# Transformer decoder layer: self-attention, cross-attention and a gated expert feed-forward

A Trainium2 kernel in raw Bass, and a series of changes to it. Each change is traced through the code, then its result is given.

The kernel handles the batch in chunks of four 128-token blocks: two chunks are unrolled, a `Fori` loop runs the middle ones, and the last is unrolled again. In each chunk the tensor engine (pe) does the projections, scores and value products of self-attention and of 16-head cross-attention, while the expert steps of the previous chunk are interleaved as `step(n)` calls. act computes exponentials and the high parts of split operands, dve does maxima, normalisation and low parts, pool builds constants, masks the exponentials and fills Vpad, and sp issues the DMAs. The PSUM tensors pT0, pT1, pS, pO, pG, pY and pH are reused throughout. Order between engines, and within one engine where it matters, comes from explicit semaphore counts, most of which grow with the chunk, block, unit or step index.

## The inputs

The reference program's inputs, by name, type and shape:

~~~text
x: float32 [32, 128, 128]
ctx_1024: float32 [32, 128, 128]
L0_attn_W_query: float32 [128, 128]
L0_attn_W_key: float32 [128, 128]
L0_attn_W_value: float32 [128, 128]
L0_xattn_w_q: float32 [128, 128]
L0_xattn_b_q: float32 [128]
L0_xattn_w_k: float32 [128, 128]
L0_xattn_b_k: float32 [128]
L0_xattn_w_v: float32 [128, 128]
L0_xattn_b_v: float32 [128]
L0_xattn_w_o: float32 [128, 128]
L0_xattn_b_o: float32 [128]
L0_ffn_gate_w: float32 [8, 128]
L0_ffn_w1: float32 [8, 128, 512]
L0_ffn_b1: float32 [8, 512]
L0_ffn_w2: float32 [8, 512, 128]
L0_ffn_b2: float32 [8, 128]
~~~

## The kernel

This version passes the check below. Parts that the changes do not touch are left out, as marked.

~~~python
from contextlib import ExitStack
import concourse.bass as bass
from concourse import mybir
F32 = mybir.dt.float32
F32R = mybir.dt.float32r
BF16 = mybir.dt.bfloat16
U32 = mybir.dt.uint32
ALU = mybir.AluOpType
ACT = mybir.ActivationFunctionType
AX_X = mybir.AxisListType.X
P = 128
NB = 4
TOK = NB * P
HEADS = 16
DH = P // HEADS
GROUPS = 4
HPG = HEADS // GROUPS
UNITS = NB * GROUPS
EXPERTS = 8
KF = 4
STEPS = EXPERTS * KF
RING = 3
LAG = 2
AHEAD = 5
MASKED = -1e30
EPS = 1e-5
SECOND_BANK = (1, 3)
W_STEPS = tuple(range(5, 13)) + tuple(range(20, 28))
NORM_UNIT = 1
A_STEPS = 15
def wait(eng, sem, value):
    if not isinstance(value, int) or value > 0:
        eng.wait_ge(sem, value)
def before(p, n, ring):
    return STEPS * p + max(n - ring + 1, 0)
def decoder_layer(nc, x, ctx_in, Wq_s, Wk_s, Wv_s, w_q, b_q, w_k, b_k, w_v, b_v, w_o, b_o,
                  gate_w, w1, b1, w2, b2, out):
    B = x.shape[0]
    CHUNKS = B // NB
    SCALE_S = float(P) ** -0.5
    SCALE_X = float(DH) ** -0.5
# ... lines 42 to 44 left out
    with ExitStack() as stack:
        def sb(name, shape, dt=F32):
            return stack.enter_context(nc.sbuf_tensor(name, shape, dt))
        def sem(name):
            return stack.enter_context(nc.semaphore(name))
# ... lines 50 to 75 left out
        X = sb("X", [P, 2, NB, P])
        C = sb("C", [P, NB, P])
# ... lines 78 to 82 left out
        PT = sb("PT", [P, 2, TOK])
# ... lines 84 to 102 left out
        OT = sb("OT", [P, P])
# ... lines 104 to 132 left out
        def pb(name):
            return stack.enter_context(nc.psum_tensor(name, [P, TOK], F32))
# ... lines 135 to 168 left out
        def wait_apart(eng, sem, value):
            if not isinstance(value, int):
                value = eng.to_reg(value)
                eng.wait_ge(selected, 1)
            wait(eng, sem, value)
        def X_of(c):
            return X[:, bass.ds(c % 2, 1), :, :].rearrange("p a b d -> p (a b) d")
        def cols_of(t, b):
            return t[:, b * P:(b + 1) * P]
        def tiles(t):
            return t[:, :].rearrange("p (b n) -> p b n", b=NB)
        @block.sync
        def _(sp):
            sp.dma_start(X[:, 0, :, :], x_v[0]).then_inc(x_in, 16)
# ... lines 183 to 193 left out
            sp.dma_start(C[:, :, :], ctx_v[0]).then_inc(c_in, 16)
            sp.wait_ge(cast_done, 1)
            sp.wait_ge(aqk_ps, 1)
            sp.dma_start(w_stage, w1.rearrange("e h f -> h e f")).then_inc(w1_in, 16)
            def spread(bd, st, slot, b, done):
                for j in range(HPG):
                    sp.dma_start(bd[32 * j:32 * j + 32, slot, :, j, :].bitcast(F32),
                                 st[32 * j:32 * j + 32, :, b * P:(b + 1) * P].bitcast(F32)).then_inc(done[slot], 16)
            def transfers(c, last, experts):
                if not last:
                    wait_apart(sp, x2_done, NB * c)
# ... lines 205 to 234 left out
            def store(p):
                wait_apart(sp, out_ready, p + 1)
                src = x2[:, bass.ds((p + 1) % 2, 1), :, :].rearrange("p a b d -> p (a b) d")
                sp.dma_start(out_v[bass.ds(p, 1)].rearrange("a p b d -> p (a b) d"), src).then_inc(out_done, 16)
# ... lines 239 to 246 left out
        def _(pool):
            pool.memset(Gb[:, 0, 2 * P:3 * P], 0.0).then_inc(zeroed, 1)
            pool.memset(identf[:, :], 0.0).then_inc(sel_step, 1)
            pool.wait_ge(sel_step, 1)
            pool.affine_select(out=identf[:, :], in_=identf[:, :], compare_op=ALU.not_equal, fill=1.0, base=0,
                               pattern=[[-1, P]], channel_multiplier=1).then_inc(ident_ready, 1)
            pool.memset(maskb[:, :], 0.0)
            pool.memset(head_rows[:, :], 0.0)
# ... lines 255 to 257 left out
            pool.memset(V4[:, :, :], 0.0)
            pool.memset(minus_half[:, :], -0.5)
            for e in range(EXPERTS):
                pool.memset(expert_no[:, e:e + 1], float(e))
            pool.memset(gcol[:, :], 0.0)
            pool.memset(mcol[:, :], 0.0).then_inc(sel_step, 1)
            pool.wait_ge(sel_step, 2)
            pool.affine_select(out=maskb[:, :], in_=maskb[:, :], compare_op=ALU.is_ge, fill=MASKED, base=0,
                               pattern=[[-1, P]], channel_multiplier=1)
            pick = ((PT[:, 0, :], slice(0, 2)), (PT[:, 1, :], slice(2, 4)),
                    (yacc[:, :], slice(0, 4, 2)),
                    (V4[:, :, :].rearrange("p b n -> p (b n)"), slice(1, 4, 2)))
            for t, copies in pick:
                v = t.rearrange("p (h i d) -> p h i d", h=HEADS, d=DH)[:, :, copies, :]
                pool.affine_select(out=v, in_=v, compare_op=ALU.not_equal, fill=1.0, base=0,
                                   pattern=[[-DH, HEADS], [0, 2], [-1, DH]], channel_multiplier=1)
            for base in (0, -HEADS):
                pool.affine_select(out=head_rows[:, :], in_=head_rows[:, :], compare_op=ALU.not_equal, fill=1.0,
                                   base=base, pattern=[[-1, HEADS]], channel_multiplier=1).then_inc(sel_step, 1)
                pool.wait_ge(sel_step, 3 if base == 0 else 4)
            for base in (0, -EXPERTS):
                v = Gb[:, 1, 0:EXPERTS]
                pool.affine_select(out=v, in_=v, compare_op=ALU.not_equal, fill=1.0, base=base,
                                   pattern=[[-1, EXPERTS]], channel_multiplier=1).then_inc(sel_step, 1)
                if base == 0:
                    pool.wait_ge(sel_step, 5)
            pool.wait_ge(sel_step, 6)
            pool.memset(smx[:, :], 0.0).then_inc(selected, 1)
            def power(ve, rs, n):
                return pool.tensor_tensor(rs, ve, minus_half[:, 0:n], ALU.pow)
            def fill_vpad(c, b):
                wait_apart(pool, pv_ps, UNITS * c + GROUPS * (b - 1))
                wait_apart(pool, vx_ready, c + 1)
                w = P + 2 * DH
                for half in range(2):
                    flat = Vpad[:, b % 2, 8 * half:8 * half + 8, :].rearrange("p h n -> p (h n)")
                    vals = V4[:, b, 64 * half:64 * half + 64].rearrange("p (h d) -> p h d", d=DH)
                    pool.tensor_copy(flat[:, 0:7 * w].rearrange("p (h n) -> p h n", n=w)[:, :, 0:DH], vals[:, 0:7, :])
                    ins = pool.tensor_copy(flat[:, 7 * w:7 * w + DH], vals[:, 7, :])
                ins.then_inc(vpad_ready, 1)
            def keep_causal(c, u):
                wait_apart(pool, exp_done, UNITS * c + u + 1)
                v = PT[:, u % 2, :].rearrange("p (h q) -> p h q", h=HPG)
                pool.affine_select(out=v, in_=v, compare_op=ALU.is_ge, fill=0.0, base=0,
                                   pattern=[[0, HPG], [1, P]], channel_multiplier=-1).then_inc(keep_done, 1)
            def expert_step(p, n):
                e, r = divmod(n - 6, KF)
                if r == 0 and 1 <= e < EXPERTS:
                    pool.wait_ge(y_scaled, EXPERTS * p + e + 1)
                    pool.tensor_tensor(yacc[:, :], yacc[:, :], yt[:, :], ALU.add).then_inc(y_added, 1)
                    pool.wait_ge(y_added, (EXPERTS - 1) * p + e)
            def third_power(c, b):
                pool.wait_ge(ve3_done, NB * c + b + 1)
                power(ve3[:, :], rs3[:, :], 1).then_inc(rs3_done, 1)
            def norm_power(i):
                pool.wait_ge(ln_ve, i)
                power(ve1[:, :], rs1[:, :], NB).then_inc(ln_rstd, 1)
            def body(c, last, experts):
                p = c - 1
                def step(n):
                    if experts:
                        expert_step(p, n)
                for n in range(7):
                    step(n)
                norm_power(2 * c + 2)
                if not experts:
                    pool.wait_ge(vpad_init, 2)
                fill_vpad(c, 0)
                fill_vpad(c, 1)
                pool.wait_ge(xn_ready, 2 * c + 2)
                for b in range(NB):
                    ins = pool.tensor_tensor(X_of(c)[:, b, :], X_of(c)[:, b, :], bo[:, :], ALU.add)
                ins.then_inc(x1b_ready, 1)
                for n in range(7, A_STEPS):
                    step(n)
                for u in range(UNITS):
                    b, g = divmod(u, GROUPS)
                    keep_causal(c, u)
                    if g == 1 and 2 <= b + 1 < NB:
                        fill_vpad(c, b + 1)
                    if g == 2 and b >= 1:
                        third_power(c, b - 1)
                    if u == NORM_UNIT + 1 and not last:
                        norm_power(2 * c + 3)
                    step(A_STEPS + u)
                step(31)
                step(32)
                third_power(c, NB - 1)
                step(33)
                step(34)
            norm_power(1)
            pool.memset(Qbd[:, :, :, :, :].bitcast(F32), 0.0).then_inc(bd_zeroed, 1)
            body(0, False, False)
            body(1, False, True)
            with pool.Fori(2, CHUNKS - 1) as c:
                body(c, False, True)
            body(CHUNKS - 1, True, True)
            for n in range(STEPS + 3):
                expert_step(CHUNKS - 1, n)
        @block.scalar
        def _(act):
            def copy(dst, src):
                return act.activation(dst, src, ACT.Copy)
            def expert_step(p, n):
                if n < STEPS:
                    act.wait_ge(up_ps, STEPS * p + n + 1)
                    wait(act, dn_ps, before(p, n, RING))
                    act.activation(h_hi[:, n % RING, :], pH[n % 2][:, :], ACT.Relu, bias=cols[:, B1 + n:B1 + n + 1])
                    wait(act, lo_ready, before(p, n, RING))
                    act.activation(h_full[:, n % RING, :], pH[n % 2][:, :], ACT.Relu,
                                   bias=cols[:, B1 + n:B1 + n + 1]).then_inc(relu_done, 1)
                if n % KF == 3 and n < STEPS:
                    e = n // KF
                    act.wait_ge(gb_ps, EXPERTS * p + e + 1)
                    wait(act, y_scaled, EXPERTS * p + max(e - 1, 0))
                    copy(Gb[:, e % 2, :], pG[:, :]).then_inc(gb_ready, 1)
            def gates_T(p):
                act.wait_ge(gT_ps, p + 1)
                wait(act, gb_ps, EXPERTS * p)
                copy(gT[:, :], pG[:, :]).then_inc(gT_ready, 1)
            def stack_evac(dst, ps, done, c):
                for g in (0, 2):
                    act.wait_ge(ps, GROUPS * c + g + 1)
                    copy(dst[:, g, :], pT0[:, :]).then_inc(done, 1)
                    yield
            def third_T(c, b):
                act.wait_ge(x3T_ps, NB * c + b + 1)
                wait(act, oT_ps, c - 1)
                copy(x3_hi[:, bass.ds(c % 2, 1), b * P:(b + 1) * P].rearrange("p a n -> p (a n)"),
                     pG[:, 0:P]).then_inc(x3hi_ready, 1)
            def first_T(c):
                act.wait_ge(xT_ps, 2 * c + 1)
                copy(xnT[:, :], pT0[:, :]).then_inc(xnT_ready, 1)
            def gates_exp(p):
                act.wait_ge(ex_in_done, p + 1)
                act.activation(ex[:, :, :], ex[:, :, :], ACT.Exp).then_inc(ex_done, 1)
            def weights_hi(n):
                e = n % EXPERTS
                act.wait_ge(w1_in if n < EXPERTS else w2_in, 16)
                dst = w1_hi[:, e] if n < EXPERTS else w2_hi[:, e].rearrange("p k n -> p (k n)")
                copy(dst, w_stage[:, e, :]).then_inc(w_hi, 1)
            def body(c, last, experts):
                p = c - 1
                def step(n):
                    if experts:
                        expert_step(p, n)
                    elif n in W_STEPS:
                        weights_hi(W_STEPS.index(n))
                act.wait_ge(g_ps, c + 1)
                copy(GT, pS[:, :]).then_inc(gt_ready, 1)
                act.wait_ge(k_ps, c + 1)
                wait(act, qst_ps, GROUPS * c)
                act.activation(qk_hi[:, :], pT0[:, :], ACT.Identity, bias=cols[:, BK:BK + 1]).then_inc(qkhi_ready, 1)
                for b in range(NB):
                    act.wait_ge(nmx_ready, c + 1)
                    ins = act.activation(cols_of(Ps, b), cols_of(pS, b), ACT.Exp, bias=nmx[:, b:b + 1],
                                         scale=SCALE_S, accum_out=sden[:, b:b + 1])
                ins.then_inc(p_ready, 1)
                step(0)
                kst = stack_evac(Kst, kst_ps, kst_a, c)
                wait(act, st_ps, UNITS * c)
                next(kst)
                if experts:
                    gates_exp(p)
                step(1)
                next(kst)
                step(2)
                act.wait_ge(pt_ps, c + 1)
                copy(PTs[:, :, :].rearrange("p b n -> p (b n)"), pO[:, :]).then_inc(pts_ready, 1)
                if experts:
                    gates_T(p)
                for n in range(3, 9):
                    step(n)
                act.wait_ge(xT_ps, 2 * c + 2)
                copy(xnT[:, :], pO[:, :]).then_inc(xnT_ready, 1)
                step(9)
                act.wait_ge(q_ps, c + 1)
                act.wait_ge(kst_ps, GROUPS * (c + 1))
# ... lines 436 to 445 left out
                def m_T(b):
                    act.wait_ge(mT_ps, NB * c + b + 1)
                    wait(act, st_ps, UNITS * c + GROUPS * (b - 1))
                    copy(mT[:, b % 2, :], pG_b).then_inc(mT_ready, 1)
                def o_T(b):
                    act.wait_ge(ot_ps, NB * c + b + 1)
                    wait(act, x3T_ps, NB * c + b)
                    copy(OT[:, :], pG[:, 0:P]).then_inc(ot_ready, 1)
                m_T(0)
                for u in range(UNITS):
                    b, g = divmod(u, GROUPS)
                    act.wait_ge(st_ps, UNITS * c + u + 1)
                    wait(act, pv_ps, UNITS * c + u - 1)
                    act.activation(PT[:, u % 2, :], pT[u % 2][:, :], ACT.Exp, scale=SCALE_X).then_inc(exp_done, 1)
                    if g == 0 and b >= 2:
                        third_T(c, b - 2)
                    if g == 1 and b >= 1:
                        o_T(b - 1)
                    if g == 3 and b + 1 < NB:
                        m_T(b + 1)
                    step(A_STEPS + u)
                third_T(c, NB - 2)
                step(31)
                if not last:
                    first_T(c + 1)
                o_T(NB - 1)
                third_T(c, NB - 1)
            act.wait_ge(sel_step, 2)
            act.activation(srden[:, 0:1], minus_half[:, 0:1], ACT.Exp)
            first_T(0)
            act.wait_ge(cast_done, 1)
            body(0, False, False)
            body(1, False, True)
            with act.Fori(2, CHUNKS - 1) as c:
                body(c, False, True)
            body(CHUNKS - 1, True, True)
            gates_exp(CHUNKS - 1)
# ... lines 483 to 486 left out
        def _(dve):
            def norm_stats(src, i):
                for b in range(NB):
                    ins = dve.bn_stats(st1[:, b, :], src[:, b, :])
                ins.then_inc(ln_stat, 1)
                wait_apart(dve, ln_stat, i)
                for b in range(NB):
                    ins = dve.bn_aggr(mv1[:, b, :], st1[:, b, :])
                ins.then_inc(ln_agg, 1)
                dve.wait_ge(ln_agg, i)
                dve.tensor_scalar(ve1[:, :], mv1[:, :, 1], EPS, None, ALU.add).then_inc(ln_ve, 1)
            def norm_apply(src, i, batches=range(NB)):
                dve.wait_ge(ln_rstd, i)
                for b in batches:
                    ins = dve.tensor_scalar(xn[:, b, :], src[:, b, :], mv1[:, b, 0:1], rs1[:, b:b + 1],
                                            ALU.subtract, ALU.mult)
                if b == NB - 1:
                    ins.then_inc(xn_ready, 1)
            def vpad_constants():
                dve.memset(Vpad[:, :, :, :], 0.0).then_inc(vpad_init, 1)
                dve.wait_ge(vpad_init, 1)
                for s in range(2):
                    for h in range(HEADS):
                        c0 = 2 * DH * (h % 8) + DH
                        ins = dve.memset(Vpad[:, s, h, c0:c0 + DH], 1.0)
                ins.then_inc(vpad_init, 1)
            vpad_constants()
            dve.memset(Kbd[:, :, :, :, :].bitcast(F32), 0.0).then_inc(bd_zeroed, 1)
            dve.wait_ge(x_in, 16)
            norm_stats(X_of(0), 1)
            dve.wait_ge(selected, 1)
            dve.tensor_copy(identb[:, :], identf[:, :])
            for t, src in ((q_hi_sel, PT[:, 0, :]), (q_lo_sel, PT[:, 1, :]),
                           (k_hi_sel, yacc[:, :]),
                           (k_lo_sel, V4[:, :, :].rearrange("p b n -> p (b n)"))):
                dve.tensor_copy(t[:, :, :].rearrange("p g n -> p (g n)"), src)
            dve.tensor_copy(expert_rows[:, :], Gb[:, 1, 0:EXPERTS]).then_inc(cast_done, 1)
            dve.wait_ge(setup_T, 1)
            dve.tensor_copy(Gb[:, 1, P:3 * P], pH0[:, 0:2 * P])
            dve.tensor_copy(cols[:, :], pH0[:, 2 * P:2 * P + 64])
            dve.tensor_copy(gw[:, :], pH0[:, 2 * P + GW:2 * P + GW + EXPERTS]).then_inc(setup_cp, 1)
            norm_apply(X_of(0), 1)
            dve.wait_ge(aqk_ps, 1)
            dve.tensor_copy(Aqk[:, :], pH1[:, 0:P]).then_inc(aqk_ready, 1)
            def weights_lo(n):
                e = n % EXPERTS
                hi, lo = (w1_hi[:, e], w1_lo[:, e]) if n < EXPERTS else (
                    t[:, e].rearrange("p k n -> p (k n)") for t in (w2_hi, w2_lo))
                dve.wait_ge(w_hi, n + 1)
                dve.tensor_tensor(lo, w_stage[:, e, :], hi.bitcast(F32), ALU.subtract).then_inc(w_lo, 1)
            def expert_scale(p, e):
                dve.wait_ge(dn_ps, STEPS * p + KF * (e + 1))
                dve.wait_ge(gb_ready, EXPERTS * p + e + 1)
                if e == 0:
                    wait(dve, oT_ps, p)
                else:
                    wait(dve, y_added, (EXPERTS - 1) * p + e - 1)
                dve.scalar_tensor_tensor(out=(yacc if e == 0 else yt)[:, :], in0=pY[:, :],
                                         scalar=cols[:, B2 + e:B2 + e + 1], in1=Gb[:, e % 2, :],
                                         op0=ALU.add, op1=ALU.mult).then_inc(y_scaled, 1)
            def expert_step(p, n):
                e, r = divmod(n - LAG - KF + 1, KF)
                if r == 0 and e >= 0:
                    expert_scale(p, e)
                if n < STEPS:
                    dve.wait_ge(relu_done, STEPS * p + n + 1)
                    wait(dve, dn_ps, before(p, n, RING))
                    dve.tensor_tensor(h_lo[:, n % RING, :], h_full[:, n % RING, :], h_hi[:, n % RING, :].bitcast(F32),
                                      ALU.subtract).then_inc(lo_ready, 1)
            def out_add(p):
                dve.wait_ge(oT_ps, p + 1)
                v = x2[:, bass.ds((p + 1) % 2, 1), :, :].rearrange("p a b d -> p (a b d)")
                dve.tensor_tensor(v, pG[:, :], v, ALU.add).then_inc(out_ready, 1)
            def third_x2(c, b):
                v = x2[:, bass.ds((c + 1) % 2, 1), b, :].rearrange("p a d -> p (a d)")
                dve.wait_ge(wo_ps, NB * c + b + 1)
                dve.wait_ge(x1b_ready, c + 1)
                if b == 0:
                    wait(dve, out_done, 16 * (c - 1))
                dve.tensor_tensor(v, pG[:, 0:P], X_of(c)[:, b, :], ALU.add).then_inc(x2_done, 1)
                wait_apart(dve, x2_done, NB * c + b + 1)
                dve.bn_stats(st3[:, :], v).then_inc(st3_done, 1)
                wait_apart(dve, st3_done, NB * c + b + 1)
                dve.bn_aggr(mv3[:, :], st3[:, :]).then_inc(mv3_done, 1)
                dve.wait_ge(mv3_done, NB * c + b + 1)
                dve.tensor_scalar(ve3[:, :], mv3[:, 1:2], EPS, None, ALU.add).then_inc(ve3_done, 1)
            def third_norm(c, b):
                dve.wait_ge(rs3_done, NB * c + b + 1)
                wait(dve, x3T_ps, NB * c + b)
                v = x2[:, bass.ds((c + 1) % 2, 1), b, :].rearrange("p a d -> p (a d)")
                dve.tensor_scalar(x3n[:, :], v, mv3[:, 0:1], rs3[:, :], ALU.subtract, ALU.mult).then_inc(x3n_ready, 1)
            def third_T(c, b):
                dve.wait_ge(x3T_ps, NB * c + b + 1)
                dve.wait_ge(x3hi_ready, NB * c + b + 1)
                dve.wait_ge(vpad_ready, NB * c + b + 1)
                dve.tensor_copy(x3T[:, b * P:(b + 1) * P], pG[:, 0:P]).then_inc(x3T_ready, 1)
                dve.wait_ge(x3T_ready, NB * c + b + 1)
                hi, lo = (t[:, bass.ds(c % 2, 1), b * P:(b + 1) * P].rearrange("p a n -> p (a n)") for t in (x3_hi, x3_lo))
                dve.tensor_tensor(lo, x3T[:, b * P:(b + 1) * P], hi.bitcast(F32), ALU.subtract).then_inc(x3_ready, 1)
            def gates_softmax(c):
                wait_apart(dve, lg_copied, c + 1)
                for b in range(NB):
                    ins = dve.max(top[:, b, :], lg[:, b, :])
                ins.then_inc(top_done, 1)
                dve.wait_ge(top_done, c + 1)
                dve.tensor_tensor(ex[:, :, :], lg[:, :, :], top[:, :, 0:1].to_broadcast([P, NB, EXPERTS]),
                                  ALU.subtract).then_inc(ex_in_done, 1)
            def gates_top(c):
                for b in range(NB):
                    ins = dve.max_index(topi[:, b, :], top[:, b, :], lg[:, b, :])
                ins.then_inc(topi_done, 1)
                dve.wait_ge(topi_done, c + 1)
                dve.tensor_copy(topf[:, :, :], topi[:, :, :]).then_inc(topf_done, 1)
# ... lines 600 to 606 left out
                dve.wait_ge(ex_done, c + 1)
                dve.tensor_reduce(gden[:, :], ex[:, :, :], AX_X, ALU.add).then_inc(gate_step, 1)
                dve.wait_ge(gate_step, 5 * c + 2)
                dve.reciprocal(grden[:, :], gden[:, :])
# ... lines 611 to 621 left out
            def body(c, last, experts):
                p = c - 1
                def step(n):
                    if experts:
                        expert_step(p, n)
                    elif n in W_STEPS:
                        weights_lo(W_STEPS.index(n))
                dve.wait_ge(cT_ps, c + 1)
                dve.tensor_copy(cT[:, :], pT1[:, :]).then_inc(cT_ready, 1)
                dve.wait_ge(vs_ps, c + 1)
                dve.tensor_copy(Vs[:, :, :].rearrange("p b n -> p (b n)"), pO[:, :]).then_inc(vs_ready, 1)
                def low(ps, bias, i):
                    dve.wait_ge(ps, c + 1)
                    dve.wait_ge(qkhi_ready, i)
                    dve.scalar_tensor_tensor(out=qk_lo[:, :], in0=pT0[:, :], scalar=cols[:, bias:bias + 1],
                                             in1=qk_hi[:, :].bitcast(F32), op0=ALU.add,
                                             op1=ALU.subtract).then_inc(qklo_ready, 1)
                low(k_ps, BK, 2 * c + 1)
                dve.wait_ge(ss_ps, c + 1)
                dve.tensor_reduce(smx[:, :], tiles(pS), AX_X, ALU.max).then_inc(smax_done, 1)
                dve.wait_ge(smax_done, c + 1)
                dve.tensor_scalar(nmx[:, :], smx[:, :], -SCALE_S, None, ALU.mult).then_inc(nmx_ready, 1)
                dve.wait_ge(vx_ps, c + 1)
                wait(dve, lg_ps, c)
                wait(dve, x3_ready, NB * c)
                dve.tensor_tensor(V4[:, :, :], tiles(pT1), bv[:, :].unsqueeze(1).to_broadcast([P, NB, P]),
                                  ALU.add).then_inc(vx_ready, 1)
                if experts:
                    gates_softmax(p)
                def stack(dst, ps, done, g):
                    dve.wait_ge(ps, GROUPS * c + g + 1)
                    dve.tensor_copy(dst[:, g, :], pT1[:, :]).then_inc(done, 1)
                wait(dve, st_ps, UNITS * c)
                step(0)
# ... lines 656 to 660 left out
                dve.wait_ge(p_ready, c + 1)
                dve.reciprocal(srden[:, :], sden[:, :]).then_inc(srden_done, 1)
                step(2)
                step(3)
                dve.wait_ge(srden_done, c + 1)
                dve.wait_ge(pvs_ps, c + 1)
                for b in range(NB):
                    ins = dve.scalar_tensor_tensor(out=X_of(c)[:, b, :], in0=cols_of(pS, b), scalar=srden[:, b:b + 1],
                                                   in1=X_of(c)[:, b, :], op0=ALU.mult, op1=ALU.add)
                ins.then_inc(x1_done, 1)
                step(4)
                wait_apart(dve, x1_done, c + 1)
# ... lines 673 to 684 left out
                def unit_max(t):
# ... lines 686 to 690 left out
                    if g == GROUPS - 1:
                        dve.wait_ge(max_done, UNITS * c + t + 1)
                        wait(dve, mT_ps, NB * c + b)
                        dve.tensor_scalar(mcol[:, 0:HEADS], mx[:, b % 2, :], -1.0, None, ALU.mult).then_inc(m_hi, 1)
                        dve.wait_ge(m_hi, NB * c + b + 1)
                        dve.scalar_tensor_tensor(out=mcol[:, HEADS:2 * HEADS], in0=mx[:, b % 2, :], scalar=-1.0,
                                                 in1=mcol[:, 0:HEADS], op0=ALU.mult,
                                                 op1=ALU.subtract).then_inc(mcol_ready, 1)
                def normalise(b):
                    i = NB * c + b + 1
                    heads = pO[:, 0:2 * P].rearrange("p (h n) -> p h n", h=HEADS)
                    dve.wait_ge(pv_ps, UNITS * c + GROUPS * (b + 1))
                    dve.reciprocal(rden[:, :], heads[:, :, DH]).then_inc(o_rec, 1)
                    dve.wait_ge(o_rec, i)
                    wait(dve, ot_ps, i - 1)
                    dve.tensor_tensor(On[:, :].rearrange("p (h d) -> p h d", h=HEADS), heads[:, :, 0:DH],
                                      rden[:, :].unsqueeze(2).to_broadcast([P, HEADS, DH]),
                                      ALU.mult).then_inc(on_ready, 1)
                unit_max(0)
                step(12)
# ... lines 711 to 759 left out
        def _(pe):
            last_G = [None, None]
            def take_G(reader, count):
                if last_G[0] is not None:
                    wait(pe, *last_G)
                last_G[0], last_G[1] = reader, count
            def up(p, n):
                e, k = divmod(n, KF)
                if n == 0:
                    pe.wait_ge(x3_ready, NB * (p + 1))
                wait(pe, relu_done, before(p, n, 2))
                rh, rl = (t[:, bass.ds(p % 2, 1), :].rearrange("p a n -> p (a n)") for t in (x3_hi, x3_lo))
                wh, wl = w1_hi[:, e, k * P:(k + 1) * P], w1_lo[:, e, k * P:(k + 1) * P]
                pe.matmul(pH[n % 2][:, :], wh, rh, start=True, stop=False)
                pe.matmul(pH[n % 2][:, :], wh, rl, start=False, stop=False)
                pe.matmul(pH[n % 2][:, :], wl, rh, start=False, stop=True).then_inc(up_ps, 1)
            def down(p, n):
                e, k = divmod(n, KF)
                pe.wait_ge(lo_ready, STEPS * p + n + 1)
                if k == 0:
                    wait(pe, y_scaled, EXPERTS * p + e)
                rh, rl = h_hi[:, n % RING, :], h_lo[:, n % RING, :]
                wh, wl = w2_hi[:, e, k, :], w2_lo[:, e, k, :]
                pe.matmul(pY[:, :], wh, rh, start=(k == 0), stop=False)
                pe.matmul(pY[:, :], wl, rh, start=False, stop=False)
                pe.matmul(pY[:, :], wh, rl, start=False, stop=(k == KF - 1)).then_inc(dn_ps, 1)
            def expert_step(p, n, between=None):
                if n < STEPS:
                    up(p, n)
                if between is not None:
                    between()
                if LAG <= n < STEPS + LAG:
                    down(p, n - LAG)
                if n % KF == 3 and n < STEPS:
                    e = n // KF
                    pe.wait_ge(gT_ready, p + 1)
                    take_G(gb_ready, EXPERTS * p + e + 1)
                    pe.matmul(pG[:, :], expert_rows[:, e:e + 1].to_broadcast([P, P]), gT[:, :],
                              start=True, stop=True).then_inc(gb_ps, 1)
            def transposes(bank, src, done):
                for b in range(NB):
                    mm = pe.transpose(cols_of(bank, b), src(b), identf[:, :])
                mm.then_inc(done, 1)
            def products(bank, lhsT, rhs, done):
                for b in range(NB):
                    mm = pe.matmul(cols_of(bank, b), lhsT(b), rhs(b), start=True, stop=True)
                mm.then_inc(done, 1)
            def gates_T(p):
                pe.wait_ge(gcol_ready, p + 1)
                take_G(gT_ready, p + 1)
                transposes(pG, lambda b: gcol[:, 2 * EXPERTS * b:2 * EXPERTS * b + P], gT_ps)
            def out_T(p):
                pe.wait_ge(y_added, (EXPERTS - 1) * (p + 1))
                take_G(out_ready, p + 1)
                transposes(pG, lambda b: cols_of(yacc, b), oT_ps)
            def first_T(c):
                pe.wait_ge(xn_ready, 2 * c + 1)
                wait(pe, exp_done, UNITS * c)
                transposes(pT0, lambda b: xn[:, b, :], xT_ps)
            def context_T(c):
                pe.wait_ge(c_in, 16 * (c + 1))
                transposes(pT1, lambda b: C[:, b, :], cT_ps)
            def self_queries(c):
                pe.wait_ge(xnT_ready, 2 * c + 1)
                wait(pe, max_done, UNITS * c)
                pe.matmul(pS[:, :], Aqk[:, :], xnT[:, :], start=True, stop=True).then_inc(g_ps, 1)
            def self_values(c):
                wait(pe, on_ready, NB * c)
                products(pO, lambda b: cols_of(xnT, b), lambda b: wvs[:, :], vs_ps)
            def body(c, last, experts):
                p = c - 1
                def step(n, between=None):
                    if experts:
                        expert_step(p, n, between)
                    elif between is not None:
                        between()
                pe.wait_ge(cT_ready, c + 1)
                pe.matmul(pT0[:, :], wkx[:, :], cT[:, :], start=True, stop=True).then_inc(k_ps, 1)
                pe.wait_ge(gt_ready, c + 1)
                products(pS, lambda b: cols_of(xnT, b), lambda b: cols_of(GT, b), ss_ps)
                products(pT1, lambda b: cols_of(cT, b), lambda b: wvx[:, :], vx_ps)
                step(0)
                def stack(hi_sel, lo_sel, g, done):
                    bank = pT[g % 2]
                    pe.matmul(bank[:, :], hi_sel[:, g, :], qk_hi[:, :], start=True, stop=False)
                    pe.matmul(bank[:, :], lo_sel[:, g, :], qk_lo[:, :], start=False, stop=True).then_inc(done, 1)
                pe.wait_ge(qklo_ready, 2 * c + 1)
                stack(k_hi_sel, k_lo_sel, 0, kst_ps)
                pe.wait_ge(vx_ready, c + 1)
                stack(k_hi_sel, k_lo_sel, 1, kst_ps)
                step(1)
# ... lines 851 to 881 left out
                def scores(t):
                    b, g = divmod(t, GROUPS)
                    if g == 0:
                        pe.wait_ge(kbd_in[b % 2], 16 * HPG * (2 * c + b // 2 + 1))
                    if t == 0:
                        pe.wait_ge(x1_done, c + 1)
                    if t < GROUPS:
                        pe.wait_ge((qst_a, qst_d)[g % 2], 2 * c + 1 + g // 2)
                    bank = pO if t in SECOND_BANK else pS
                    wait(pe, max_done, UNITS * c + (t if t >= AHEAD else max(t - 1, 0)))
                    pe.matmul(bank[:, :], Qst[:, g, b * P:(b + 1) * P],
                              Kbd[:, b % 2, g, :, :].rearrange("p h k -> p (h k)"), start=True, stop=False)
                    pe.matmul(tiles(bank), identb[:, :], maskb[:, :].unsqueeze(1).to_broadcast([P, HPG, P]),
                              start=False, stop=True).then_inc(s_ps, 1)
                def maxima_T(b):
                    pe.wait_ge(mcol_ready, NB * c + b + 1)
                    take_G(mT_ready, NB * c + b + 1)
                    pe.transpose(pG_b, mcol[:, :], identb[:, :]).then_inc(mT_ps, 1)
                def scores_T(u):
# ... lines 901 to 908 left out
                    for j in range(HPG):
                        h = HPG * g + j
                        mm = pe.matmul(bank[:, j * P:(j + 1) * P], head_rows[:, h:h + 1].to_broadcast([P, P]),
                                       mT[:, b % 2, :], start=False, stop=(j == HPG - 1))
                    mm.then_inc(st_ps, 1)
                def values(u):
                    b, g = divmod(u, GROUPS)
                    pe.wait_ge(keep_done, UNITS * c + u + 1)
                    if g == 0:
                        pe.wait_ge(vpad_ready, NB * c + b + 1)
                        if b == 0:
                            pe.wait_ge(max_done, UNITS * c + SECOND_BANK[-1] + 1)
                        wait(pe, on_ready, NB * c + b)
                    for j in range(HPG):
                        h = HPG * g + j
                        half = h // 8
                        mm = pe.matmul(cols_of(pO, half), PT[:, u % 2, j * P:(j + 1) * P],
                                       Vpad[:, b % 2, h, :], start=(h % 8 == 0), stop=(h % 8 == 7))
                    mm.then_inc(pv_ps, 1)
                def o_T(b):
                    pe.wait_ge(on_ready, NB * c + b + 1)
                    take_G(ot_ready, NB * c + b + 1)
                    pe.transpose(pG[:, 0:P], On[:, :], identf[:, :]).then_inc(ot_ps, 1)
                def project(b):
                    take_G(x2_done, NB * c + b + 1)
                    pe.matmul(pG[:, 0:P], OT[:, :], wo[:, :], start=True, stop=True).then_inc(wo_ps, 1)
                def third_T(b):
                    pe.wait_ge(x3n_ready, NB * c + b + 1)
                    take_G(x3T_ready, NB * c + b + 1)
                    pe.transpose(pG[:, 0:P], x3n[:, :], identf[:, :]).then_inc(x3T_ps, 1)
                scores(0)
                step(12)
# ... lines 941 to 947 left out
                for u in range(UNITS):
                    b, g = divmod(u, GROUPS)
                    scores_T(u)
                    if u + AHEAD < UNITS:
                        scores(u + AHEAD)
                    if g == 3 and b + 1 < NB:
                        maxima_T(b + 1)
                    if g == 0 and b >= 2:
                        third_T(b - 2)
                    if g == 1 and b >= 1:
                        o_T(b - 1)
                    step(A_STEPS + u, None if u == 0 else lambda: values(u - 1))
                    if g == 1 and b >= 1:
                        project(b - 1)
                values(UNITS - 1)
                third_T(NB - 2)
                step(31)
                if not last:
# ... lines 966 to 980 left out
                for b in range(NB):
                    mm = pe.matmul(pG[:, b * EXPERTS:(b + 1) * EXPERTS], cols_of(x3T, b), gw[:, :],
                                   start=True, stop=True)
                mm.then_inc(lg_ps, 1)
            pe.wait_ge(ident_ready, 1)
            pe.wait_ge(wts_in, 16 * 9)
# ... lines 987 to 1011 left out
_INS = ['x', 'ctx_1024', 'L0_attn_W_query', 'L0_attn_W_key', 'L0_attn_W_value', 'L0_xattn_w_q', 'L0_xattn_b_q',
        'L0_xattn_w_k', 'L0_xattn_b_k', 'L0_xattn_w_v', 'L0_xattn_b_v', 'L0_xattn_w_o', 'L0_xattn_b_o',
        'L0_ffn_gate_w', 'L0_ffn_w1', 'L0_ffn_b1', 'L0_ffn_w2', 'L0_ffn_b2']
def kernel(**inputs):
# ... lines 1016 to 1021 left out
    for name in _INS:
        a = _np.ascontiguousarray(inputs[name])
        arrays[f"in_{name}_dram"] = a
        args.append(nc.dram_tensor(f"in_{name}_dram", a.shape, _mybir.dt.from_np(a.dtype), kind="ExternalInput").ap())
    out = nc.dram_tensor("out_0_dram", inputs['x'].shape, _mybir.dt.float32, kind="ExternalOutput").ap()
# ... lines 1027 to 1030 left out
~~~

## The check

Each version is built for the chip and then run in the instruction-level simulator with its race detector on. The run must end, and the outputs must be finite and agree with the reference within bounds. A version can fail by a data race (a PSUM bank conflict among them), a semaphore race, a deadlock, NaN or inf, wrong values, a read of memory that it has not written, or a refusal by the build. The simulator fills memory that was never written with NaN and refuses most reads of bytes that still belong to an earlier tile.

## Change 1, to the kernel above

~~~diff
--- before.py
+++ after.py
@@ -173,6 +173,8 @@
             wait(eng, sem, value)
         def X_of(c):
             return X[:, bass.ds(c % 2, 1), :, :].rearrange("p a b d -> p (a b) d")
+        def O_of(b):
+            return pO[:, 2 * P * (b % 2):2 * P * (b % 2 + 1)]
         def cols_of(t, b):
             return t[:, b * P:(b + 1) * P]
         def tiles(t):
@@ -698,7 +700,7 @@
                                                  op1=ALU.subtract).then_inc(mcol_ready, 1)
                 def normalise(b):
                     i = NB * c + b + 1
-                    heads = pO[:, 0:2 * P].rearrange("p (h n) -> p h n", h=HEADS)
+                    heads = O_of(b).rearrange("p (h n) -> p h n", h=HEADS)
                     dve.wait_ge(pv_ps, UNITS * c + GROUPS * (b + 1))
                     dve.reciprocal(rden[:, :], heads[:, :, DH]).then_inc(o_rec, 1)
                     dve.wait_ge(o_rec, i)
@@ -783,11 +785,9 @@
                 pe.matmul(pY[:, :], wh, rh, start=(k == 0), stop=False)
                 pe.matmul(pY[:, :], wl, rh, start=False, stop=False)
                 pe.matmul(pY[:, :], wh, rl, start=False, stop=(k == KF - 1)).then_inc(dn_ps, 1)
-            def expert_step(p, n, between=None):
+            def expert_step(p, n):
                 if n < STEPS:
                     up(p, n)
-                if between is not None:
-                    between()
                 if LAG <= n < STEPS + LAG:
                     down(p, n - LAG)
                 if n % KF == 3 and n < STEPS:
@@ -828,11 +828,9 @@
                 products(pO, lambda b: cols_of(xnT, b), lambda b: wvs[:, :], vs_ps)
             def body(c, last, experts):
                 p = c - 1
-                def step(n, between=None):
+                def step(n):
                     if experts:
-                        expert_step(p, n, between)
-                    elif between is not None:
-                        between()
+                        expert_step(p, n)
                 pe.wait_ge(cT_ready, c + 1)
                 pe.matmul(pT0[:, :], wkx[:, :], cT[:, :], start=True, stop=True).then_inc(k_ps, 1)
                 pe.wait_ge(gt_ready, c + 1)
@@ -918,11 +916,11 @@
                         pe.wait_ge(vpad_ready, NB * c + b + 1)
                         if b == 0:
                             pe.wait_ge(max_done, UNITS * c + SECOND_BANK[-1] + 1)
-                        wait(pe, on_ready, NB * c + b)
+                        wait(pe, on_ready, NB * c + b - 1)
                     for j in range(HPG):
                         h = HPG * g + j
                         half = h // 8
-                        mm = pe.matmul(cols_of(pO, half), PT[:, u % 2, j * P:(j + 1) * P],
+                        mm = pe.matmul(cols_of(O_of(b), half), PT[:, u % 2, j * P:(j + 1) * P],
                                        Vpad[:, b % 2, h, :], start=(h % 8 == 0), stop=(h % 8 == 7))
                     mm.then_inc(pv_ps, 1)
                 def o_T(b):
@@ -952,11 +950,13 @@
                         scores(u + AHEAD)
                     if g == 3 and b + 1 < NB:
                         maxima_T(b + 1)
+                    if u >= 1:
+                        values(u - 1)
                     if g == 0 and b >= 2:
                         third_T(b - 2)
                     if g == 1 and b >= 1:
                         o_T(b - 1)
-                    step(A_STEPS + u, None if u == 0 else lambda: values(u - 1))
+                    step(A_STEPS + u)
                     if g == 1 and b >= 1:
                         project(b - 1)
                 values(UNITS - 1)
~~~

The change alternates attention blocks between two halves of pO, loosens the on_ready wait in values by one block, and issues values(u - 1) before third_T, o_T and step. Two things are to be checked: whether the on_ready wait keeps pe's writes to pO apart from normalise's reads of that bank, and whether keep_done for values(u - 1) is reachable without the pe work now behind it.

`pb` makes each PSUM tensor `[P, TOK]` of F32, so pO is 512 words per partition: one 2048-byte bank. `O_of(0)` and `O_of(1)` are columns 0 to 255 and 256 to 511 of that bank. `normalise(0)` starts when pv_ps is 4 and reads `O_of(0)` twice, the second read raising on_ready to 1. In `values(4)` c is 0 and b is 1, so `wait(pe, on_ready, NB * c + b - 1)` asks for 0, and the helper `wait` issues nothing for 0. The other waits there, keep_done at 5 and vpad_ready at 2, are raised by pool. pe's last wait on dve before them, max_done 10 in `scores(10)`, counts unit maxima, not normalise's reads. `o_T(0)`, which asks for on_ready 1, now stands behind `values(4)`.

For the second place, keep_done 5 needs exp_done 5, and act's exponential needs st_ps 5 from `scores_T(4)` and pv_ps 3, both issued in earlier iterations. That place holds.

The first does not. pe writes `O_of(1)` while `dve.reciprocal(rden[:, :], heads[:, :, DH])` may still be reading `O_of(0)`. The Trainium skill's PSUM page says that such a pair collides even on disjoint columns of one bank.

Verdict: it fails with a data race.

Result: the version failed with a data race.

~~~text
PsumBankConflict: PSUM bank conflict (core 0): PE WRITE(pO) and the earlier DVE READ(pO) both use PSUM bank 3, partitions 0-31, and nothing orders them: the earlier instruction is DVE instruction #122 and engine PE is only synchronized with DVE instructions through #121. Two engines may not access one 2048-byte PSUM bank within the same 32-partition quadrant at the same time, reads included and whether or not their bytes overlap (here partitions 0-127 on DVE and 0-127 on PE): the bank is one single-ported RAM per partition and the hardware does not arbitrate. On trn2 the NEFF runs to completion and NRT reports TRAINIUM_NC_ERROR_TYPE_PSUM_COLLISION (NRT_EXEC_COMPLETED_WITH_ERR, code 1004), a colliding read can return corrupted data and a colliding Activation or DVE write is mostly dropped; measured for every pairing of a PE write, an Activation read or write and a DVE read or write in one block, clean across quadrants and across banks. Order the two with a semaphore wait, or put them on different banks. (neuron-cc's scheduler fences such pairs, in a pass concourse does not run; Tile serializes the accesses to each PSUM bank.)
[cut]
~~~

## Change 2, to the kernel above

~~~diff
--- before.py
+++ after.py
@@ -280,8 +280,8 @@
                 pool.affine_select(out=v, in_=v, compare_op=ALU.not_equal, fill=1.0, base=base,
                                    pattern=[[-1, EXPERTS]], channel_multiplier=1).then_inc(sel_step, 1)
                 if base == 0:
-                    pool.wait_ge(sel_step, 5)
-            pool.wait_ge(sel_step, 6)
+                    pool.wait_ge(sel_step, 4)
+            pool.wait_ge(sel_step, 5)
             pool.memset(smx[:, :], 0.0).then_inc(selected, 1)
             def power(ve, rs, n):
                 return pool.tensor_tensor(rs, ve, minus_half[:, 0:n], ALU.pow)
@@ -321,7 +321,7 @@
                     step(n)
                 norm_power(2 * c + 2)
                 if not experts:
-                    pool.wait_ge(vpad_init, 2)
+                    pool.wait_ge(vpad_init, 1)
                 fill_vpad(c, 0)
                 fill_vpad(c, 1)
                 pool.wait_ge(xn_ready, 2 * c + 2)
@@ -346,6 +346,7 @@
                 step(33)
                 step(34)
             norm_power(1)
+            pool.memset(Kbd[:, :, :, :, :].bitcast(F32), 0.0)
             pool.memset(Qbd[:, :, :, :, :].bitcast(F32), 0.0).then_inc(bd_zeroed, 1)
             body(0, False, False)
             body(1, False, True)
@@ -408,12 +409,15 @@
                 act.wait_ge(k_ps, c + 1)
                 wait(act, qst_ps, GROUPS * c)
                 act.activation(qk_hi[:, :], pT0[:, :], ACT.Identity, bias=cols[:, BK:BK + 1]).then_inc(qkhi_ready, 1)
+                step(0)
+                if experts:
+                    gates_exp(p)
+                step(1)
                 for b in range(NB):
                     act.wait_ge(nmx_ready, c + 1)
                     ins = act.activation(cols_of(Ps, b), cols_of(pS, b), ACT.Exp, bias=nmx[:, b:b + 1],
                                          scale=SCALE_S, accum_out=sden[:, b:b + 1])
                 ins.then_inc(p_ready, 1)
-                step(0)
                 kst = stack_evac(Kst, kst_ps, kst_a, c)
                 wait(act, st_ps, UNITS * c)
                 next(kst)
~~~

The change lowers two sel_step waits and the vpad_init wait on pool by one, adds a pool memset of Kbd, and puts act's step(0), gates_exp and step(1) ahead of the Ps exponentials, taking only step(0) from its later place. Two things are to be checked: whether each affine_select on Gb finishes before the next access to those bytes, and whether Vpad holds all its constants before fill_vpad's vpad_ready lets pe read it.

pool raises sel_step six times: the memsets of identf and mcol (1, 2), the selects on head_rows (3, 4) and those on `v = Gb[:, 1, 0:EXPERTS]` (5, 6). The Gb selects work in place, with `out=v, in_=v`. Between them now stands `pool.wait_ge(sel_step, 4)`, a count already demanded after the second head_rows select. It passes at once, so the select with base -EXPERTS reads v with no wait on the write before it. The stale read on the Trainium skill's GPSIMD page concerns partitions written by another core; here each core reads back its own, so it is the race detector's rule that is broken.

In Vpad the ones fill columns 16(h%8)+8 to +15 and the values 16(h%8) to +7, so they never overlap, and `fill_vpad` also waits for vx_ready, raised behind `vpad_constants()` on dve's FIFO queue.

act holds a second fault: its later `gates_exp(p)` and `step(1)` remain, so both run twice. With experts False in `body(0)`, that begins in `body(1)`, after this setup.

Verdict: it fails with a data race.

Result: the version failed with a data race.

~~~text
RaceCondition: Single-core race (core 0)
READ(work) without proper synchronization with prior op WRITE(work) which is Pool instruction #33, but this READ is only synchronized with Pool instructions through #32.
Prior Instruction I-373 :  PL TensorScalarAffineSelect out=[dt.float32@work_set+2048:[[4608, 128], [1, 8]]] in=[R[Pool_val_1065353216_374], dt.float32@work_set+2048:[[4608, 128], [1, 8]]] base=0 pattern=[[-1, 8]] channel_multiplier=1 compare_op=AluOpType.not_equal fill_value=nan  update:S[sel_step]++1
Current Instruction I-377 :  PL TensorScalarAffineSelect out=[dt.float32@work_set+2048:[[4608, 128], [1, 8]]] in=[R[Pool_val_1065353216_378], dt.float32@work_set+2048:[[4608, 128], [1, 8]]] base=-8 pattern=[[-1, 8]] channel_multiplier=1 compare_op=AluOpType.not_equal fill_value=nan  update:S[sel_step]++1
~~~

## Change 3, to the kernel above

~~~diff
--- before.py
+++ after.py
@@ -534,6 +534,14 @@
                     t[:, e].rearrange("p k n -> p (k n)") for t in (w2_hi, w2_lo))
                 dve.wait_ge(w_hi, n + 1)
                 dve.tensor_tensor(lo, w_stage[:, e, :], hi.bitcast(F32), ALU.subtract).then_inc(w_lo, 1)
+            def vpad_constants():
+                dve.memset(Vpad[:, :, :, :], 0.0).then_inc(setup_cp, 1)
+                dve.wait_ge(setup_cp, 2)
+                for s in range(2):
+                    for h in range(HEADS):
+                        c0 = 2 * DH * (h % 8) + DH
+                        ins = dve.memset(Vpad[:, s, h, c0:c0 + DH], 1.0)
+                ins.then_inc(vpad_init, 1)
             def expert_scale(p, e):
                 dve.wait_ge(dn_ps, STEPS * p + KF * (e + 1))
                 dve.wait_ge(gb_ready, EXPERTS * p + e + 1)
@@ -578,7 +586,6 @@
             def third_T(c, b):
                 dve.wait_ge(x3T_ps, NB * c + b + 1)
                 dve.wait_ge(x3hi_ready, NB * c + b + 1)
-                dve.wait_ge(vpad_ready, NB * c + b + 1)
                 dve.tensor_copy(x3T[:, b * P:(b + 1) * P], pG[:, 0:P]).then_inc(x3T_ready, 1)
                 dve.wait_ge(x3T_ready, NB * c + b + 1)
                 hi, lo = (t[:, bass.ds(c % 2, 1), b * P:(b + 1) * P].rearrange("p a n -> p (a n)") for t in (x3_hi, x3_lo))
@@ -627,6 +634,8 @@
                     elif n in W_STEPS:
                         weights_lo(W_STEPS.index(n))
                 dve.wait_ge(cT_ps, c + 1)
+                wait(dve, lg_ps, c)
+                wait(dve, x3_ready, NB * c)
                 dve.tensor_copy(cT[:, :], pT1[:, :]).then_inc(cT_ready, 1)
                 dve.wait_ge(vs_ps, c + 1)
                 dve.tensor_copy(Vs[:, :, :].rearrange("p b n -> p (b n)"), pO[:, :]).then_inc(vs_ready, 1)
@@ -637,6 +646,13 @@
                                              in1=qk_hi[:, :].bitcast(F32), op0=ALU.add,
                                              op1=ALU.subtract).then_inc(qklo_ready, 1)
                 low(k_ps, BK, 2 * c + 1)
+                dve.wait_ge(vx_ps, c + 1)
+                wait(dve, vpad_ready, NB * c)
+                dve.tensor_tensor(V4[:, :, :], tiles(pT1), bv[:, :].unsqueeze(1).to_broadcast([P, NB, P]),
+                                  ALU.add).then_inc(vx_ready, 1)
+                if experts:
+                    gates_softmax(p)
+                step(0)
                 dve.wait_ge(ss_ps, c + 1)
                 dve.tensor_reduce(smx[:, :], tiles(pS), AX_X, ALU.max).then_inc(smax_done, 1)
                 dve.wait_ge(smax_done, c + 1)
~~~

On dve the change adds an unused second vpad_constants, an extra V4 sum, gates_softmax and step(0) before the smx reduction, and adds or moves certain waits. Two things are to be checked: whether relu_done can reach the added step(0)'s count before dve raises nmx_ready, and whether vx_ready, ex_in_done and lo_ready still rise by the amounts their waiters count.

In `body(1)` p is 0, and the added step(0) asks for relu_done 1. act raises it in its own step(0), which stands behind the Ps exponentials and their `act.wait_ge(nmx_ready, c + 1)`, here 2. dve raises nmx_ready to 2 only after the added step(0). That circle cannot open, but in `body(0)` experts is False and 0 is not in W_STEPS, so step(0) does nothing there. Chunk 0 is met first.

In chunk 0 dve now issues the V4 sum twice, since the original stays in place. Each reads `tiles(pT1)`, waits for vx_ps 1 and raises vx_ready. The first makes vx_ready 1, all that `pe.wait_ge(vx_ready, c + 1)` asks, and pe goes on to `stack(k_hi_sel, k_lo_sel, 1, kst_ps)`. Its bank for g = 1 is the one dve's `stack` copies out as `pT1[:, :]`.

The second sum's own waits are vx_ps 1, already met, and lg_ps and x3_ready at 0, which `wait` skips. None counts pe's stack matmuls, so dve can read pT1 while pe writes that bank.

Verdict: it fails with a data race.

Result: the version failed with a data race.

~~~text
PsumBankConflict: PSUM bank conflict (core 0): DVE READ(pT1) and the earlier PE WRITE(pT1) both use PSUM bank 2, partitions 0-31, and nothing orders them: the earlier instruction is PE instruction #30 and engine DVE is only synchronized with PE instructions through #26. Two engines may not access one 2048-byte PSUM bank within the same 32-partition quadrant at the same time, reads included and whether or not their bytes overlap (here partitions 0-127 on PE and 0-127 on DVE): the bank is one single-ported RAM per partition and the hardware does not arbitrate. On trn2 the NEFF runs to completion and NRT reports TRAINIUM_NC_ERROR_TYPE_PSUM_COLLISION (NRT_EXEC_COMPLETED_WITH_ERR, code 1004), a colliding read can return corrupted data and a colliding Activation or DVE write is mostly dropped; measured for every pairing of a PE write, an Activation read or write and a DVE read or write in one block, clean across quadrants and across banks. Order the two with a semaphore wait, or put them on different banks. (neuron-cc's scheduler fences such pairs, in a pass concourse does not run; Tile serializes the accesses to each PSUM bank.)
[cut]
~~~

## Change 4, to the kernel above

~~~diff
--- before.py
+++ after.py
@@ -173,6 +173,8 @@
             wait(eng, sem, value)
         def X_of(c):
             return X[:, bass.ds(c % 2, 1), :, :].rearrange("p a b d -> p (a b) d")
+        def O_of(b):
+            return pO[:, 2 * P * (b % 2):2 * P * (b % 2 + 1)]
         def cols_of(t, b):
             return t[:, b * P:(b + 1) * P]
         def tiles(t):
@@ -698,7 +700,7 @@
                                                  op1=ALU.subtract).then_inc(mcol_ready, 1)
                 def normalise(b):
                     i = NB * c + b + 1
-                    heads = pO[:, 0:2 * P].rearrange("p (h n) -> p h n", h=HEADS)
+                    heads = O_of(b).rearrange("p (h n) -> p h n", h=HEADS)
                     dve.wait_ge(pv_ps, UNITS * c + GROUPS * (b + 1))
                     dve.reciprocal(rden[:, :], heads[:, :, DH]).then_inc(o_rec, 1)
                     dve.wait_ge(o_rec, i)
@@ -783,11 +785,9 @@
                 pe.matmul(pY[:, :], wh, rh, start=(k == 0), stop=False)
                 pe.matmul(pY[:, :], wl, rh, start=False, stop=False)
                 pe.matmul(pY[:, :], wh, rl, start=False, stop=(k == KF - 1)).then_inc(dn_ps, 1)
-            def expert_step(p, n, between=None):
+            def expert_step(p, n):
                 if n < STEPS:
                     up(p, n)
-                if between is not None:
-                    between()
                 if LAG <= n < STEPS + LAG:
                     down(p, n - LAG)
                 if n % KF == 3 and n < STEPS:
@@ -828,11 +828,9 @@
                 products(pO, lambda b: cols_of(xnT, b), lambda b: wvs[:, :], vs_ps)
             def body(c, last, experts):
                 p = c - 1
-                def step(n, between=None):
+                def step(n):
                     if experts:
-                        expert_step(p, n, between)
-                    elif between is not None:
-                        between()
+                        expert_step(p, n)
                 pe.wait_ge(cT_ready, c + 1)
                 pe.matmul(pT0[:, :], wkx[:, :], cT[:, :], start=True, stop=True).then_inc(k_ps, 1)
                 pe.wait_ge(gt_ready, c + 1)
@@ -922,7 +920,7 @@
                     for j in range(HPG):
                         h = HPG * g + j
                         half = h // 8
-                        mm = pe.matmul(cols_of(pO, half), PT[:, u % 2, j * P:(j + 1) * P],
+                        mm = pe.matmul(cols_of(O_of(b), half), PT[:, u % 2, j * P:(j + 1) * P],
                                        Vpad[:, b % 2, h, :], start=(h % 8 == 0), stop=(h % 8 == 7))
                     mm.then_inc(pv_ps, 1)
                 def o_T(b):
@@ -952,11 +950,13 @@
                         scores(u + AHEAD)
                     if g == 3 and b + 1 < NB:
                         maxima_T(b + 1)
+                    if u >= 1:
+                        values(u - 1)
                     if g == 0 and b >= 2:
                         third_T(b - 2)
                     if g == 1 and b >= 1:
                         o_T(b - 1)
-                    step(A_STEPS + u, None if u == 0 else lambda: values(u - 1))
+                    step(A_STEPS + u)
                     if g == 1 and b >= 1:
                         project(b - 1)
                 values(UNITS - 1)
~~~

The change alternates attention blocks between two halves of pO through O_of, keeps the on_ready wait in values, and issues values(u - 1) before third_T, o_T and step. Two things are to be checked: whether normalise reads the half that values filled before any other write to pO reaches it, and whether keep_done and on_ready for values(u - 1) are reachable without the pe work now behind it.

`values` writes block b at `cols_of(O_of(b), half)`, columns 256(b%2) + 128·half, and `normalise(b)` reads within the same 256 columns after pv_ps reaches `UNITS * c + GROUPS * (b + 1)`, all four units. pO is still one bank, so the halves alone separate nothing. `wait(pe, on_ready, NB * c + b)` does: normalise raises on_ready once per block, on its last read, so block b + 1 starts behind both reads of block b. `scores` uses pO only for t of 1 and 3, and `values(0)` waits for max_done `UNITS * c` + 4. `self_values(c)` waits for on_ready `NB * c`.

In iteration u, with counts taken from the chunk's start, `values(u - 1)` needs exp_done u, hence st_ps u from `scores_T(u - 1)` and pv_ps u - 2 from `values(u - 3)`, both issued earlier. act first passes step(13 + u): its up_ps comes from pe's iteration u - 2, and its lo_ready 11 + u is below the 13 + u that pe's `down(12 + u)` already awaited. For u - 1 = 4b the on_ready count equals that of `o_T(b - 1)`, which the version it starts from already places ahead of `step`.

Verdict: it passes the check.

Result: the version passed the check.

## Change 5, to the kernel above

~~~diff
--- before.py
+++ after.py
@@ -261,7 +261,9 @@
                 pool.memset(expert_no[:, e:e + 1], float(e))
             pool.memset(gcol[:, :], 0.0)
             pool.memset(mcol[:, :], 0.0).then_inc(sel_step, 1)
-            pool.wait_ge(sel_step, 2)
+            pool.wait_ge(sel_step, 1)
+            pool.affine_select(out=identf[:, :], in_=identf[:, :], compare_op=ALU.not_equal, fill=1.0, base=0,
+                               pattern=[[-1, P]], channel_multiplier=1)
             pool.affine_select(out=maskb[:, :], in_=maskb[:, :], compare_op=ALU.is_ge, fill=MASKED, base=0,
                                pattern=[[-1, P]], channel_multiplier=1)
             pick = ((PT[:, 0, :], slice(0, 2)), (PT[:, 1, :], slice(2, 4)),
@@ -274,14 +276,14 @@
             for base in (0, -HEADS):
                 pool.affine_select(out=head_rows[:, :], in_=head_rows[:, :], compare_op=ALU.not_equal, fill=1.0,
                                    base=base, pattern=[[-1, HEADS]], channel_multiplier=1).then_inc(sel_step, 1)
-                pool.wait_ge(sel_step, 3 if base == 0 else 4)
+                pool.wait_ge(sel_step, 2 if base == 0 else 3)
             for base in (0, -EXPERTS):
                 v = Gb[:, 1, 0:EXPERTS]
                 pool.affine_select(out=v, in_=v, compare_op=ALU.not_equal, fill=1.0, base=base,
                                    pattern=[[-1, EXPERTS]], channel_multiplier=1).then_inc(sel_step, 1)
                 if base == 0:
-                    pool.wait_ge(sel_step, 5)
-            pool.wait_ge(sel_step, 6)
+                    pool.wait_ge(sel_step, 4)
+            pool.wait_ge(sel_step, 5)
             pool.memset(smx[:, :], 0.0).then_inc(selected, 1)
             def power(ve, rs, n):
                 return pool.tensor_tensor(rs, ve, minus_half[:, 0:n], ALU.pow)
@@ -321,7 +323,7 @@
                     step(n)
                 norm_power(2 * c + 2)
                 if not experts:
-                    pool.wait_ge(vpad_init, 2)
+                    pool.wait_ge(vpad_init, 1)
                 fill_vpad(c, 0)
                 fill_vpad(c, 1)
                 pool.wait_ge(xn_ready, 2 * c + 2)
@@ -346,6 +348,7 @@
                 step(33)
                 step(34)
             norm_power(1)
+            pool.memset(Kbd[:, :, :, :, :].bitcast(F32), 0.0)
             pool.memset(Qbd[:, :, :, :, :].bitcast(F32), 0.0).then_inc(bd_zeroed, 1)
             body(0, False, False)
             body(1, False, True)
~~~

On pool the change adds a second affine_select on identf, lowers the later sel_step waits and the vpad_init wait by one, and adds a memset of Kbd. Two things are to be checked: whether every write to identf is complete before ident_ready lets pe read it, and whether the sel_step waits cover each select on head_rows and Gb before the next access to the same bytes.

identf is cleared by a memset that raises sel_step to 1; pool waits for 1, and an in-place select then writes the diagonal and raises ident_ready. The memset of mcol later raises sel_step to 2. The added select again has `out=identf[:, :], in_=identf[:, :]`, and the wait in front of it is now `pool.wait_ge(sel_step, 1)`. That count was reached by the identf memset, before the first select was issued, so it says nothing about that select's write. The added select reads identf unordered behind it, and ident_ready can let pe pass before the rewrite ends.

The head_rows selects raise sel_step to 3 and 4, and the waits after them ask for 2 and 3; the Gb selects raise it to 5 and 6, against 4 and 5. Each is one short, so these in-place pairs are uncovered too, but they come later on pool's queue and identf is met first.

Each Q7 core rereads only partitions it wrote, and the Trainium skill's GPSIMD page describes staleness for another core's, so the select pair breaks the race detector's rule alone.

Verdict: it fails with a data race.

Result: the version failed with a data race.

~~~text
RaceCondition: Single-core race (core 0)
READ(identf) without proper synchronization with prior op WRITE(identf) which is Pool instruction #8, but this READ is only synchronized with Pool instructions through #6.
Prior Instruction I-329 :  PL TensorScalarAffineSelect out=[dt.float32@identf_set:[[128, 128], [1, 128]]] in=[R[Pool_val_1065353216_330], dt.float32@identf_set:[[128, 128], [1, 128]]] base=0 pattern=[[-1, 128]] channel_multiplier=1 compare_op=AluOpType.not_equal fill_value=nan  update:S[ident_ready]++1
Current Instruction I-350 :  PL TensorScalarAffineSelect out=[dt.float32@identf_set:[[128, 128], [1, 128]]] in=[R[Pool_val_1065353216_351], dt.float32@identf_set:[[128, 128], [1, 128]]] base=0 pattern=[[-1, 128]] channel_multiplier=1 compare_op=AluOpType.not_equal fill_value=nan 
  F
~~~
